# A change to a kernel

A Trainium2 kernel in raw Bass. Each change is traced through the code before it is run; then its result is given, and at the end why.

## The inputs

From the reference program:

~~~python
kernel_name = 'mk_seq_postln_d1_jaxref_r4_e7b352'
~~~

The reference program's inputs, by name, type and shape:

~~~text
L0_attn_x: float32 [1, 4096, 256]
L0_attn_time_decay: float32 [256]
L0_attn_time_first: float32 [256]
L0_attn_time_mix_k: float32 [1, 1, 256]
L0_attn_time_mix_v: float32 [1, 1, 256]
L0_attn_time_mix_r: float32 [1, 1, 256]
L0_attn_Wk: float32 [256, 256]
L0_attn_Wv: float32 [256, 256]
L0_attn_Wr: float32 [256, 256]
L0_attn_Wo: float32 [256, 256]
L0_ffn_w_gate: int32 [768, 256]
L0_ffn_w_up: int32 [768, 256]
L0_ffn_w_down: int32 [256, 768]
~~~

## The kernel

This version passes the check below. Parts that the changes do not touch are left out, as marked.

~~~python
import concourse.bass as bass
from concourse import mybir
from contextlib import ExitStack
def rwkv_swiglu_kernel(nc: bass.Bass, xT: bass.AP, x: bass.AP, params: bass.AP, wk: bass.AP, wv: bass.AP,
                       wr: bass.AP, wo: bass.AP, wg: bass.AP, wu: bass.AP, wd: bass.AP, out: bass.AP):
    f32 = mybir.dt.float32
    f32r = mybir.dt.float32r
    i32 = mybir.dt.int32
    ALU = mybir.AluOpType
    ACT = mybir.ActivationFunctionType
    P = 128
    T, C = x.shape
    H = wd.shape[0]
    N = 512
    NC = T // N + 1
    CH = C // P
    NT = N // P
    NM = H // P
    NP = NM - 2
    NH = 3
    SCALE = 1.0 / 127.0
    EPS = 1e-5
    EXACT = 4096.0
    START = -1e38
    DECAY, FIRST, MIX = 0, 1, 2
    K, V, R = range(3)
    IN_NEW, IN_OLD, OUT = range(3)
    NW = 3
    CAP = 30.0
# ... lines 30 to 33 left out
    with ctx:
        def sb(name, shape, dt=f32):
            return ctx.enter_context(nc.sbuf_tensor(name, shape, dt))
        def ps(name, shape):
            return ctx.enter_context(nc.psum_tensor(name, shape, f32))
        def sem(name):
            return ctx.enter_context(nc.semaphore(name))
        xt = sb("xt", [P, CH, N + 1])
# ... lines 42 to 47 left out
        wkT = sb("wkT", [P, CH, C])
        wrT = sb("wrT", [P, CH, C])
        wvT = sb("wvT", [P, CH, C])
# ... lines 51 to 62 left out
        out_of_range = sb("out_of_range", [P, 1])
        ones = sb("ones", [P, 1])
        zeros = sb("zeros", [P, C])
        wide = sb("wide", [1, 1], i32)
# ... lines 67 to 69 left out
        pmax = sb("pmax", [P, CH, N + 1])
        state = sb("state", [P, 2, CH, N + 1])
# ... lines 72 to 78 left out
        res1 = sb("res1", [P, NT, C])
        stats1 = sb("stats1", [P, NT, 6])
        mv1 = sb("mv1", [P, NT, 2])
        lnv1 = sb("lnv1", [P, NT])
        rstd1 = sb("rstd1", [P, NT])
        shift1 = sb("shift1", [P, NT])
        x1 = sb("x1", [P, NT, C])
# ... lines 86 to 103 left out
        bank_a = ps("bank_a", [P, 2, N])
        bank_b = ps("bank_b", [P, 2, N])
        bank_c = ps("bank_c", [P, 2, N])
        bank_d = ps("bank_d", [P, 2, N])
# ... lines 108 to 135 left out
        out_of_range_total = sem("out_of_range_total")
        wide_ready = sem("wide_ready")
        num_ready_dve = sem("num_ready_dve")
        dx0_ready = sem("dx0_ready")
        kv0_mixed = sem("kv0_mixed")
        r0_scaled = sem("r0_scaled")
        r0_mixed = sem("r0_mixed")
        dx_ready = sem("dx_ready")
        dx_scaled = sem("dx_scaled")
        mixed = sem("mixed")
        k_ready = sem("k_ready")
        r_ready = sem("r_ready")
        v_ready = sem("v_ready")
        pmax_carried = sem("pmax_carried")
        pmax_ready = sem("pmax_ready")
        gap_ready = sem("gap_ready")
        args_ready = sem("args_ready")
        out_arg_ready = sem("out_arg_ready")
        wts_ready = sem("wts_ready")
        state_carried = sem("state_carried")
# ... lines 156 to 159 left out
        num_parts = sem("num_parts")
        ln_ready = sem("ln_ready")
        rec_ready = sem("rec_ready")
        recv_ready = sem("recv_ready")
        gated = sem("gated")
        rwkv_ready = sem("rwkv_ready")
# ... lines 166 to 170 left out
        rstd1_ready = sem("rstd1_ready")
        shift1_ready = sem("shift1_ready")
        x1_ready = sem("x1_ready")
        x1T_ready = sem("x1T_ready")
        x1hi_ready = sem("x1hi_ready")
# ... lines 176 to 193 left out
        def first(c):
            return isinstance(c, int) and c == 0
        def last(c):
            return isinstance(c, int) and c == NC - 1
        def steps(c):
            return N // 2 if isinstance(c, int) and c in (0, NC - 1) else N
        def start(c):
            return 0 if first(c) else c * N - N // 2
        def x1_of(c):
            return x1_last if last(c) else x1
        def gate_bank(c):
            return bank_c if last(c) else bank_a
        def up_bank(c):
            return bank_d if last(c) else bank_b
        def halved(c):
            return N // steps(c)
        def mixes(c):
            return (c - 2) * (3 * CH) + CH
        def place(c, i):
            return (1, 0, 2)[i] if isinstance(c, int) and c == 2 else i
        @block.sync
        def _(sp):
            def rows(c):
                return bass.ds(0 if first(c) else c * NT - NT // 2, steps(c) // P)
            def load_xt(c):
                if isinstance(c, int) and c == 2:
                    sp.wait_ge(v_ready, 2 * CH)
                if not (isinstance(c, int) and c == 1):
                    sp.wait_ge(mixed, mixes(c))
                sp.dma_start(xt[:, :, 0:steps(c) + 1],
                             xT_v[:, :, bass.ds(start(c), steps(c) + 1)]).then_inc(xt_in, 16)
            def load_xrow(c):
                if not first(c):
                    sp.wait_ge(res1_ready, c * 2)
                sp.dma_start(xrow[:, 0:steps(c) // P, :],
                             x_v[:, rows(c), :]).then_inc(xrow_in, 16)
            def store(c):
                sp.wait_ge(y_ready, c * NT + NT)
                sp.dma_start(out_v[:, rows(c), :], y[:, 0:steps(c) // P, :]).then_inc(stored, 16)
            def store_half(c, b):
                sp.wait_ge(y_ready, c * NT + 2 * b + 2)
                sp.dma_start(out_v[:, bass.ds(c * NT - NT // 2 + 2 * b, 2), :],
                             y[:, 2 * b:2 * b + 2, :]).then_inc(stored, 16)
# ... lines 237 to 271 left out
        def _(pool):
            def diff(c, h):
                if h == 0:
                    pool.wait_ge(xt_in, c * 16)
                n = steps(c)
                nc.gpsimd.tensor_tensor(dx[:, h, 0:n], xt[:, h, 1:n + 1], xt[:, h, 0:n],
                                        ALU.subtract).then_inc(dx_ready, 1)
            def mixing(c, s, i, h):
                pool.wait_ge(dx_scaled, (c - 1) * (3 * CH) + (place(c, i) * CH + h + 1))
                n = steps(c)
                nc.gpsimd.tensor_tensor(mix[:, s, i, h, 0:n], mix[:, s, i, h, 0:n], xt[:, h, 0:n],
                                        ALU.add).then_inc(mixed, 1)
            def den_sum(c, h):
                pool.wait_ge(bb_ready, c * CH + (h + 1))
                pool.wait_ge(rwkv_ready, c)
                n = steps(c)
                nc.gpsimd.tensor_tensor(den[:, h, 0:n], wts[:, OUT, h, 0:n], state[:, 1, h, 0:n],
                                        ALU.add).then_inc(den_ready, 1)
            def out_arg(c, h):
                pool.wait_ge(gap_ready, c * CH + (h + 1))
                n = steps(c)
                nc.gpsimd.tensor_scalar(wts[:, OUT, h, 0:n], gap[:, h, 0:n], par[:, FIRST, h:h + 1], CAP, ALU.add,
                                        ALU.min).then_inc(out_arg_ready, 1)
            def low_part(c, m):
                pool.wait_ge(hhi_ready, c * NM + (m + 1))
                if not first(c):
                    pool.wait_ge(ffn_ready, c * 2)
                n = steps(c)
                nc.gpsimd.tensor_tensor(hlo[:, m, 0:n], hid[:, m % NH, 0:n], hhi[:, m, 0:n].bitcast(f32),
                                        ALU.subtract).then_inc(hlo_ready, 1)
            def mix_chunk(c, s, which=range(3)):
                for i in which:
                    for h in range(CH):
                        mixing(c, s, i, h)
            def diffs(c):
                for h in range(CH):
                    diff(c, h)
            def round_(j, s, ffn, ahead):
                if not last(j):
                    den_sum(j, 0)
                    den_sum(j, 1)
                if ffn:
                    for m in range(NP):
                        low_part(j - 1, m)
                if j == 1:
                    mix_chunk(2, 0, [R])
                if ahead:
                    pool.wait_ge(rwkv_ready, j + 1)
                    diffs(j + 2)
                    if j > 1:
                        mix_chunk(j + 2, s)
                if not last(j):
                    out_arg(j + 1, 0)
                    out_arg(j + 1, 1)
                if j == 1:
                    mix_chunk(3, s)
            nc.gpsimd.memset(ident[:, :], 0.0).then_inc(ident_zero, 1)
            pool.wait_ge(ident_zero, 1)
            nc.gpsimd.affine_select(out=ident[:, :], in_=ident[:, :], compare_op=ALU.not_equal, fill=1.0, base=0,
                                    pattern=[[-1, P]], channel_multiplier=1).then_inc(ident_ready, 1)
            for h in range(CH):
                pool.wait_ge(r0_scaled, h + 1)
                nc.gpsimd.tensor_tensor(mix0[:, R, h, :], mix0[:, R, h, :], xt0[:, h, 0:steps(0)],
                                        ALU.add).then_inc(r0_mixed, 1)
            pool.wait_ge(par_in, 16)
            out_arg(0, 0)
            diffs(1)
            out_arg(0, 1)
            for w_out, w_int, w_in, w_ready in ((wg_r, wg_i, wg_in, wg_ready), (wu_r, wu_i, wu_in, wu_ready),
                                                (wd_r, wd_i, wd_in, wd_ready)):
                pool.wait_ge(w_in, 16)
                nc.gpsimd.tensor_copy(w_out[:, :, :], w_int[:, :, :]).then_inc(w_ready, 1)
            mix_chunk(1, 1, [R])
            out_arg(1, 0)
            out_arg(1, 1)
            diffs(2)
            mix_chunk(2, 0, [V, K])
            pool.wait_ge(wide_ready, 1)
            any_wide = pool.value_load(wide[0:1, 0:1], min_val=0, max_val=1)
            with pool.If(any_wide == 1):
                pool.wait_ge(squares_ready, 6)
                pool.wait_ge(wg_ready, 1)
                pool.wait_ge(wu_ready, 1)
                for w_int, w_f32 in ((wg_i, wg_f), (wu_i, wu_f), (wd_i, wd_f)):
                    nc.gpsimd.tensor_copy(w_f32, w_int[:, :, :]).then_inc(ffn_w_f32_ready, 1)
            round_(1, 1, True, True)
            round_(2, 0, True, True)
# ... lines 359 to 365 left out
        def _(sc):
            def weight(c, i, h):
# ... lines 368 to 372 left out
                nc.scalar.activation(wts[:, i, h, 0:n], wts[:, i, h, 0:n], ACT.Exp,
                                     scale=-1.0 if i == IN_OLD else 1.0).then_inc(wts_ready, 1)
            def scale_dx(c, s, i, h):
                sc.wait_ge(dx_ready, (c - 1) * CH + (h + 1))
                if not (isinstance(c, int) and c < 3):
                    sc.wait_ge([k_ready, v_ready, r_ready][i], (c - 1) * CH)
                n = steps(c)
                nc.scalar.activation(mix[:, s, i, h, 0:n], dx[:, h, 0:n], ACT.Copy,
                                     scale=par[:, MIX + i, h:h + 1]).then_inc(dx_scaled, 1)
            def scale_chunk(c, s, which=range(3)):
                for i in which:
                    for h in range(CH):
                        scale_dx(c, s, i, h)
            def norm1(c):
                if first(c) or last(c):
                    return
                sc.wait_ge(shift1_ready, c)
                sc.wait_ge(x1T_ready, c * CH)
                sc.wait_ge(res2_ready, c * 2)
                for q in range(steps(c) // P):
                    nc.scalar.activation(x1_of(c)[:, q, :], res1[:, q, :], ACT.Identity, bias=shift1[:, q:q + 1],
                                         scale=rstd1[:, q:q + 1]).then_inc(x1_ready, halved(c))
            def norm2(c, rows):
                if 0 in rows:
                    sc.wait_ge(shift2_ready, c + 1)
                    if not first(c):
                        sc.wait_ge(stored, c * 16)
                for q in rows:
                    nc.scalar.activation(y[:, q, :], res2[:, q, :], ACT.Identity, bias=shift2[:, q:q + 1],
                                         scale=rstd2[:, q:q + 1]).then_inc(y_ready, halved(c))
            def log_den(c):
                sc.wait_ge(den_ready, c * CH + CH)
                n = steps(c)
                nc.scalar.activation(den[:, :, 0:n], den[:, :, 0:n], ACT.Ln, scale=2.0).then_inc(ln_ready, 1)
            def reciprocal(c):
                sc.wait_ge(ln_ready, c + 1)
                n = steps(c)
                nc.scalar.activation(den[:, :, 0:n], den[:, :, 0:n], ACT.Exp, scale=-1.0).then_inc(rec_ready, 1)
            def receptance(c):
                sc.wait_ge(r_ready, c * CH + CH)
                if not first(c):
                    sc.wait_ge(gated, c)
                n = steps(c)
                nc.scalar.activation(recv[:, :, 0:n], bank_c[:, :, 0:n], ACT.Tanh, scale=0.5).then_inc(recv_ready, 1)
            def rstd(c, mv, lnv, rs, mv_ready, lnv_ready, rstd_ready):
                sc.wait_ge(mv_ready, c * NT + NT)
                nt = steps(c) // P
                nc.scalar.activation(lnv[:, 0:nt], mv[:, 0:nt, 1], ACT.Ln, bias=eps[:, 0:1]).then_inc(lnv_ready, 1)
                sc.wait_ge(lnv_ready, c + 1)
                nc.scalar.activation(rs[:, 0:nt], lnv[:, 0:nt], ACT.Exp, scale=-0.5).then_inc(rstd_ready, 1)
            def x1_high(c, h):
                sc.wait_ge(x1T_ready, c * CH + (h + 1))
                if not first(c):
                    sc.wait_ge(up_ready, c * NM)
                n = steps(c)
                nc.scalar.activation(x1hi[:, h, 0:n], bank_b[:, h, 0:n], ACT.Copy).then_inc(x1hi_ready, 1)
            def silu(c, m):
                sc.wait_ge(gate_ready, c * NM + (m + 1))
                if not (first(c) and m < 2):
                    sc.wait_ge(hid_ready, c * NM + (m - 1))
                n = steps(c)
                nc.scalar.activation(act[:, m % 2, 0:n], gate_bank(c)[:, m % 2, 0:n], ACT.Silu,
                                     scale=SCALE).then_inc(act_ready, 1)
            def hid_high(c, m):
                sc.wait_ge(hid_ready, c * NM + (m + 1))
                if not first(c):
                    sc.wait_ge(ffn_ready, c * 2)
                n = steps(c)
                nc.scalar.activation(hhi[:, m, 0:n], hid[:, m % NH, 0:n], ACT.Copy).then_inc(hhi_ready, 1)
            def round_(j, s, ahead, nxt):
                sc.preload_act_table_set("silu_and_others")
                row_at = {1: 0, 2: 1, 3: 2, 4: 3} if not (isinstance(j, int) and j < 2) else {}
                for m in range(NM):
                    silu(j - 1, m)
                    if m == 0 and not (isinstance(j, int) and j == 1):
                        receptance(j)
                    if m == 3:
                        hid_high(j - 1, m - 1)
                    if m in row_at and row_at[m] < steps(j - 2) // P:
                        norm2(j - 2, [row_at[m]])
                    if m not in (0, 3) and not (last(j) and m == NM - 1):
                        hid_high(j - 1, m - 1)
                if isinstance(j, int) and j == 1:
                    receptance(1)
                sc.preload_act_table_set("natural_log_exp_and_others")
                log_den(j)
                if not last(j):
                    hid_high(j - 1, NM - 1)
                reciprocal(j)
                if last(j):
                    hid_high(j - 1, NM - 2)
                    hid_high(j - 1, NM - 1)
                if isinstance(j, int) and j == 1:
                    scale_chunk(2, 0, [R])
                    first_norm(j, nxt)
                    scale_chunk(3, s)
                    return
                if ahead:
                    scale_chunk(j + 2, s)
                first_norm(j, nxt)
            def first_norm(j, nxt):
                rstd(j, mv1, lnv1, rstd1, mv1_ready, lnv1_ready, rstd1_ready)
                if first(j):
                    scale_chunk(1, 1, [R])
                    x1_high(0, 0)
                    x1_high(0, 1)
                    weights(1, 0)
                    weights(1, 1)
                    scale_chunk(2, 0, [V, K])
                    return
                norm1(j)
                if not first(j) and not last(j):
                    rstd(j - 1, mv2, lnv2, rstd2, mv2_ready, lnv2_ready, rstd2_ready)
                if nxt and not first(j):
                    weights(j + 1, 0, range(2))
                x1_high(j, 0)
                x1_high(j, 1)
                if nxt and not first(j):
                    weights(j + 1, 0, [OUT])
                if nxt:
                    weights(j + 1, 1)
            def range_check(n, i):
                w_int, w_in, half = ((wg_i, wg_in, 1), (wu_i, wu_in, 1), (wd_i, wd_in, NM // 2))[n]
                sc.wait_ge(w_in, 16)
                if n + i > 0:
                    sc.wait_ge(squares_ready, 2 * n + i)
                w_half = w_int[:, i * half:(i + 1) * half, :].rearrange("p a b -> p (a b)")
                nc.scalar.activation(y[:, :, :].rearrange("p a b -> p (a b)")[:, 0:H], w_half, ACT.Square,
                                     scale=1.0 / EXACT,
                                     accum_out=squares[:, 2 * n + i:2 * n + i + 1]).then_inc(squares_ready, 1)
            def weights(c, h, which=range(NW)):
                for i in which:
                    weight(c, i, h)
            nc.scalar.dma_start(par[:, :, :], params).then_inc(par_in, 16)
            nc.scalar.dma_start(wvT[:, :, :], wv.rearrange("(h p) d -> p h d", p=P)).then_inc(wv_in, 16)
            nc.scalar.dma_start(wrT[:, :, :], wr.rearrange("(h p) d -> p h d", p=P)).then_inc(wr_in, 16)
            sc.preload_act_table_set("exp_and_others")
            sc.wait_ge(par_in, 16)
            nc.scalar.activation(decay[:, :], par[:, DECAY, :], ACT.Exp).then_inc(decay_exp, 1)
            for h in range(CH):
                sc.wait_ge(dx0_ready, h + 1)
                nc.scalar.activation(mix0[:, R, h, :], dx0[:, h, :], ACT.Copy,
                                     scale=par[:, MIX + R, h:h + 1]).then_inc(r0_scaled, 1)
            weights(0, 0)
            scale_chunk(1, 1, [K])
            range_check(0, 0)
            weights(0, 1)
            receptance(0)
            sc.preload_act_table_set("natural_log_exp_and_others")
            range_check(0, 1)
            scale_chunk(1, 1, [V])
            range_check(1, 0)
            log_den(0)
            reciprocal(0)
            range_check(1, 1)
            range_check(2, 0)
            range_check(2, 1)
            first_norm(0, True)
            round_(1, 1, True, True)
            round_(2, 0, True, True)
            with sc.Fori(3, NC - 2, 2) as j:
                round_(j, 1, True, True)
                round_(j + 1, 0, True, True)
            round_(NC - 2, 1, False, True)
# ... lines 537 to 543 left out
            sc.preload_act_table_set("natural_log_exp_and_others")
            rstd(NC - 2, mv2, lnv2, rstd2, mv2_ready, lnv2_ready, rstd2_ready)
            norm2(NC - 2, range(NT))
            rstd(NC - 1, mv2, lnv2, rstd2, mv2_ready, lnv2_ready, rstd2_ready)
        @block.vector
        def _(dve):
            def carry_max(c):
                if first(c):
                    return
                n = steps(c - 1)
                nc.vector.tensor_copy(pmax[:, :, 0:1], pmax[:, :, n:n + 1]).then_inc(pmax_carried, 1)
            def running_max(c, h):
                dve.wait_ge(k_ready, c * CH + (h + 1))
                if not first(c):
                    dve.wait_ge(pmax_carried, c)
                n = steps(c)
                nc.vector.tensor_tensor_scan(pmax[:, h, 1:n + 1], neg_decay[:, h:h + 1].broadcast_to([P, n]),
                                             bank_a[:, h, 0:n], pmax[:, h, 0:1], ALU.add,
                                             ALU.max).then_inc(pmax_ready, 1)
            def gaps(c, h):
                dve.wait_ge(pmax_ready, c * CH + (h + 1))
                n = steps(c)
                nc.vector.tensor_tensor(gap[:, h, 0:n], bank_a[:, h, 0:n], pmax[:, h, 0:n],
                                        ALU.subtract).then_inc(gap_ready, 1)
            def exp_args(c, h):
                dve.wait_ge(gap_ready, c * CH + (h + 1))
                n = steps(c)
                for i in (IN_NEW, IN_OLD):
                    nc.vector.tensor_scalar(wts[:, i, h, 0:n], gap[:, h, 0:n], decay[:, h:h + 1], 0.0, ALU.add,
                                            ALU.max if i == IN_OLD else ALU.min).then_inc(args_ready, 1)
            def weights_there(c, h):
                dve.wait_ge(wts_ready, c * (NW * CH) + (NW * h + NW))
            def carry_state(c):
                if first(c):
                    return
                n = steps(c - 1)
                nc.vector.tensor_copy(state[:, :, :, 0:1], state[:, :, :, n:n + 1]).then_inc(state_carried, 1)
            def scan_bb(c, h):
                weights_there(c, h)
                if not first(c):
                    dve.wait_ge(state_carried, c)
                n = steps(c)
                nc.vector.tensor_tensor_scan(state[:, 1, h, 1:n + 1], wts[:, IN_OLD, h, 0:n], wts[:, IN_NEW, h, 0:n],
                                             state[:, 1, h, 0:1], ALU.mult, ALU.add).then_inc(bb_ready, 1)
            def new_kv(c, h):
                dve.wait_ge(v_ready, c * CH + (h + 1))
                n = steps(c)
                nc.vector.tensor_tensor(kv[:, h, 0:n], wts[:, IN_NEW, h, 0:n], bank_d[:, h, 0:n],
                                        ALU.mult).then_inc(kv_ready, 1)
            def scan_aa(c, h):
                dve.wait_ge(kv_ready, c * CH + (h + 1))
                n = steps(c)
                nc.vector.tensor_tensor_scan(state[:, 0, h, 1:n + 1], wts[:, IN_OLD, h, 0:n], kv[:, h, 0:n],
                                             state[:, 0, h, 0:1], ALU.mult, ALU.add).then_inc(aa_ready, 1)
            def den_sum(c):
                dve.wait_ge(bb_ready, c * CH + CH)
                if not first(c):
                    dve.wait_ge(rwkv_ready, c)
                n = steps(c)
                nc.vector.tensor_tensor(den[:, :, 0:n], wts[:, OUT, :, 0:n], state[:, 1, :, 0:n],
                                        ALU.add).then_inc(den_ready, CH)
            def num_new(c):
                dve.wait_ge(aa_ready, c * CH + CH)
                n = steps(c)
                nc.vector.tensor_tensor(kv[:, :, 0:n], wts[:, OUT, :, 0:n], bank_d[:, :, 0:n],
                                        ALU.mult).then_inc(num_parts, 1)
            def numerator(c):
                dve.wait_ge(num_parts, c + 1)
                dve.wait_ge(aa_ready, c * CH + CH)
                n = steps(c)
                nc.vector.tensor_tensor(num[:, :, 0:n], kv[:, :, 0:n], state[:, 0, :, 0:n],
                                        ALU.add).then_inc(num_ready_dve, 1)
            def gate_num(c):
                dve.wait_ge(num_ready_dve, c + 1)
                dve.wait_ge(recv_ready, c + 1)
                n = steps(c)
                nc.vector.scalar_tensor_tensor(out=num[:, :, 0:n], in0=recv[:, :, 0:n], scalar=1.0, in1=num[:, :, 0:n],
# ... lines 621 to 634 left out
            def mean_var(c, stats, mv, mv_ready):
                for q in range(steps(c) // P):
                    nc.vector.bn_aggr(mv[:, q, :], stats[:, q, :]).then_inc(mv_ready, halved(c))
# ... lines 638 to 646 left out
            def norm_rows(c, out, res, mv, rs, rstd_ready, ready, count):
                dve.wait_ge(rstd_ready, c + 1)
                for q in range(steps(c) // P):
                    nc.vector.tensor_scalar(out[:, q, :], res[:, q, :], mv[:, q, 0:1], rs[:, q:q + 1],
                                            ALU.subtract, ALU.mult).then_inc(ready, count)
            def shift_rows1(c):
                dve.wait_ge(rstd1_ready, c + 1)
                nt = steps(c) // P
                nc.vector.scalar_tensor_tensor(out=shift1[:, 0:nt], in0=mv1[:, 0:nt, 0], scalar=-1.0, in1=rstd1[:, 0:nt],
                                               op0=ALU.mult, op1=ALU.mult).then_inc(shift1_ready, 1)
            def x1_low(c, h):
                dve.wait_ge(x1hi_ready, c * CH + (h + 1))
                if not first(c):
                    dve.wait_ge(up_ready, c * NM)
                n = steps(c)
                nc.vector.tensor_tensor(x1lo[:, h, 0:n], bank_b[:, h, 0:n], x1hi[:, h, 0:n].bitcast(f32),
                                        ALU.subtract).then_inc(x1lo_ready, 1)
# ... lines 664 to 673 left out
            def low_part(c, m):
                dve.wait_ge(hhi_ready, c * NM + (m + 1))
                if not first(c):
                    dve.wait_ge(ffn_ready, c * 2)
                n = steps(c)
                nc.vector.tensor_tensor(hlo[:, m, 0:n], hid[:, m % NH, 0:n], hhi[:, m, 0:n].bitcast(f32),
                                        ALU.subtract).then_inc(hlo_last_ready, 1)
            def residual2(c, banks=range(2)):
                if not first(c) and not last(c):
                    dve.wait_ge(y_ready, c * NT)
                for b in banks:
                    dve.wait_ge(ffn_ready, c * 2 + halved(c) * (b + 1))
                    nc.vector.scalar_tensor_tensor(out=(res2_last if last(c) else res2)[:, 2 * b:2 * b + 2, :], in0=ffn[:, 2 * b:2 * b + 2, :],
                                                   scalar=SCALE * SCALE, in1=x1_of(c)[:, 2 * b:2 * b + 2, :],
                                                   op0=ALU.mult, op1=ALU.add).then_inc(res2_ready, halved(c))
# ... lines 689 to 693 left out
            def round_(j, ffn, nxt):
# ... lines 695 to 729 left out
                    residual2(j - 1, [0])
                    x1_low(j, 0)
                    x1_low(j, 1)
                    residual2(j - 1, [1])
                    return
                if first(j):
                    carry_max(1)
                    running_max(1, 0)
                    norm_stats1(0)
                    running_max(1, 1)
                    gaps(1, 0)
                    norm_rows(0, x1, res1, mv1, rstd1, rstd1_ready, x1_ready, halved(0))
                    gaps(1, 1)
                    range_flag()
                    exp_args(1, 0)
                    wide_flag()
                    exp_args(1, 1)
                    x1_low(0, 0)
                    x1_low(0, 1)
                    begin_recurrence(1)
                    return
                residual2(j - 1, range(2 // halved(j - 1)))
                row_stats(j - 1, res2, stats2, res2_ready, stats2_ready)
                dve.wait_ge(stats2_ready, (j - 1) * NT + NT)
                residual1_stats(j)
                dve.wait_ge(stats1_ready, j * NT + NT)
                carry_max(j + 1)
                mean_var(j, stats1, mv1, mv1_ready)
                mean_var(j - 1, stats2, mv2, mv2_ready)
                running_max(j + 1, 0)
                shift_rows1(j)
                running_max(j + 1, 1)
                gaps(j + 1, 0)
# ... lines 763 to 768 left out
            def range_flag():
                dve.wait_ge(squares_ready, 6)
                nc.vector.tensor_reduce(squares_max[:, :], squares[:, :], mybir.AxisListType.X,
                                        ALU.max).then_inc(squares_max_ready, 1)
                dve.wait_ge(squares_max_ready, 1)
                nc.vector.tensor_scalar(out_of_range[:, :], squares_max[:, :], 1.0, None,
                                        ALU.is_gt).then_inc(out_of_range_ready, 1)
            def wide_flag():
                dve.wait_ge(out_of_range_total, 1)
                nc.vector.tensor_scalar(wide[:, :], bank_c[0:1, 0, 0:1], 1.0, None, ALU.min).then_inc(wide_ready, 1)
            def begin_recurrence(c):
                carry_state(c)
                scan_bb(c, 0)
                new_kv(c, 0)
            def norm_stats1(c):
                residual1_stats(c)
                dve.wait_ge(stats1_ready, c * NT + NT)
                mean_var(c, stats1, mv1, mv1_ready)
# ... lines 787 to 789 left out
            nc.vector.memset(pmax[:, :, 0:1], START)
            nc.vector.memset(state[:, :, :, 0:1], 0.0).then_inc(consts_ready, 1)
            def mix0_step(i, h):
                dve.wait_ge(dx0_ready, h + 1)
# ... lines 794 to 805 left out
            dve.wait_ge(decay_exp, 1)
            nc.vector.tensor_scalar(neg_decay[:, :], decay[:, :], -1.0, None, ALU.mult).then_inc(decay_ready, 1)
            dve.wait_ge(consts_ready, 1)
            dve.wait_ge(decay_ready, 1)
            for h in range(CH):
                running_max(0, h)
                gaps(0, h)
                exp_args(0, h)
            round_(0, False, True)
            round_(1, True, True)
            round_(2, True, True)
            with dve.Fori(3, NC - 2) as j:
                round_(j, True, True)
            round_(NC - 2, True, True)
            round_(NC - 1, True, False)
            for m in range(NM):
                product(NC - 1, m)
                if m in (1, 2, 3, 4):
# ... lines 824 to 835 left out
        def _(pe):
            def keep_warm(bank, times):
                for _ in range(times):
                    nc.tensor.matmul(bank[:, 0, 0:C], zeros[:, 0:P], zeros[:, :], start=True, stop=True)
            def project(c, s, i, halves=range(CH)):
                w, bank, ready = ((wkT, bank_a, k_ready), (wvT, bank_d, v_ready), (wrT, bank_c, r_ready))[i]
                if first(c):
                    mixed0 = r0_mixed if i == R else kv0_mixed
                    before = 0 if i == R else i * CH
                    pe.wait_ge(mixed0, before + 1)
                elif isinstance(c, int) and c == 1:
                    pe.wait_ge(mixed, CH)
                else:
                    pe.wait_ge(mixed, mixes(c) + (place(c, i) + 1) * CH)
                n = steps(c)
                mixed_x = mix0 if first(c) else mix[:, s]
                if not first(c):
                    if i == K:
                        pe.wait_ge(gap_ready, c * CH)
                        if not (isinstance(c, int) and c < 2):
                            pe.wait_ge(res2_ready, (c - 1) * 2)
                    elif i == V:
                        pe.wait_ge(num_parts, c)
                for d in halves:
                    if i == R and not first(c):
                        pe.wait_ge(recv_ready, c)
                    for h in range(CH):
                        if first(c) and d == 0 and h > 0:
                            pe.wait_ge(mixed0, before + h + 1)
                        mm = nc.tensor.matmul(bank[:, d, 0:n], w[:, h, d * P:(d + 1) * P], mixed_x[:, i, h, 0:n],
                                              start=(h == 0), stop=(h == CH - 1))
                    mm.then_inc(ready, 1)
            def project_last_step(i, halves=range(CH)):
                w, bank = ((wkT, bank_a), (wvT, bank_d))[i]
                pe.wait_ge(xt_in, 16)
                if i == K:
                    pe.wait_ge(gap_ready, CH)
                else:
                    pe.wait_ge(num_parts, 1)
                for d in halves:
                    for h in range(CH):
                        nc.tensor.matmul(bank[:, d, :], w[:, h, d * P:(d + 1) * P], xt[:, h, 0:N],
                                         start=(h == 0), stop=False)
            def project_change(i):
                w, bank, ready = ((wkT, bank_a, k_ready), (wvT, bank_d, v_ready))[i]
                for d in range(CH):
                    for h in range(CH):
                        pe.wait_ge(dx_scaled, i * CH + h + 1)
                        mm = nc.tensor.matmul(bank[:, d, :], w[:, h, d * P:(d + 1) * P], mix[:, 1, i, h, :],
                                              start=False, stop=(h == CH - 1))
                    mm.then_inc(ready, 1)
            def attention_out(c):
                pe.wait_ge(rwkv_ready, c + 1)
                if not first(c):
                    pe.wait_ge(hid_ready, c * NM)
# ... lines 891 to 896 left out
            def transpose_x1(c):
                pe.wait_ge(x1_ready, c * NT + NT)
                for h in range(CH):
                    for q in range(steps(c) // P):
                        mm = nc.tensor.transpose(bank_b[:, h, q * P:(q + 1) * P], x1_of(c)[:, q, h * P:(h + 1) * P],
                                                 ident[:, :])
                    mm.then_inc(x1T_ready, 1)
# ... lines 904 to 925 left out
            def down(c, tiles, full):
                w = wd_f if full else wd_r
                if 0 in tiles:
                    if last(c):
                        pe.wait_ge(res2_ready, c * 2)
                    else:
                        pe.wait_ge(act_ready, c * NM + NM)
                for m in tiles:
                    pe.wait_ge(hhi_ready, c * NM + (m + 1))
                    if m < NP:
                        pe.wait_ge(hlo_ready, c * NP + (m + 1))
                    else:
                        pe.wait_ge(hlo_last_ready, c * (NM - NP) + (m - NP + 1))
                    for q in range(steps(c) // P):
                        for part in (hhi, hlo):
                            hp = part[:, m, q * P:(q + 1) * P]
                            mm = nc.tensor.matmul(ffn[:, q, :], hp.bitcast(f32) if full else hp, w[:, m, :],
                                                  start=(m == 0 and q % 2 == 0 and part is hhi),
                                                  stop=(m == NM - 1 and part is hlo), skip_group_check=True)
                        if m == NM - 1 and q % 2 == 1:
                            mm.then_inc(ffn_ready, halved(c))
            def ffn_products(j, full):
                if full:
                    pe.wait_ge(ffn_w_f32_ready, 3)
                gate_up(j - 1, range(2), full)
                gate_up(j - 1, range(2, NM), full)
                if last(j):
                    down(j - 1, range(NM // 2), full)
                    attention_out(j)
                    down(j - 1, range(NM // 2, NM), full)
                elif isinstance(j, int) and j == 1:
                    project(1, 1, R)
                    down(0, range(3), full)
                    project(2, 0, V)
                    down(0, range(3, NM), full)
                else:
                    down(j - 1, range(NM), full)
            def round_(j, s, ffn, nxt, full=False):
                if ffn:
                    ffn_products(j, full)
                if first(j):
                    project_last_step(K)
                    project_change(K)
                    project_last_step(V, [0])
                    pe.wait_ge(wo_in, 16)
                if not last(j):
                    attention_out(j)
                if first(j):
                    project_last_step(V, [1])
                    project_change(V)
                if nxt and not first(j):
                    project(j + 1, s, K)
                    if not (isinstance(j, int) and j == 1):
                        project(j + 1, s, V)
                if last(j + 1):
                    project(j + 1, s, R)
                if isinstance(j, int) and j == 1:
                    project(j + 1, s, R, [0])
                if first(j):
                    pe.wait_ge(ident_ready, 1)
                if last(j):
                    pe.wait_ge(recv_ready, NC)
                    keep_warm(bank_c, 2)
                transpose_x1(j)
                if first(j):
                    pe.wait_ge(recv_ready, 1)
                    pe.wait_ge(out_of_range_ready, 1)
                    nc.tensor.matmul(bank_c[0:1, 0, 0:1], ones[:, :], out_of_range[:, :],
                                     start=True, stop=True).then_inc(out_of_range_total, 1)
                    pe.wait_ge(wide_ready, 1)
                if nxt and not first(j) and not last(j + 1):
                    project(j + 1, s, R, [1] if isinstance(j, int) and j == 1 else range(CH))
            pe.wait_ge(zeros_ready, 1)
            keep_warm(bank_c, 4)
# ... lines 1000 to 1023 left out
def kernel(**inputs):
# ... lines 1025 to 1042 left out
    args = [nc.dram_tensor(k, v.shape, mybir.dt.from_np(v.dtype), kind="ExternalInput").ap()
            for k, v in arrays.items()]
    out = nc.dram_tensor("out", x.shape, mybir.dt.float32, kind="ExternalOutput").ap()
# ... lines 1046 to 1049 left out
~~~

## The check

Each version is built for the chip and then run in the instruction-level simulator with its race detector on. The run must end, and the outputs must be finite and agree with the reference within bounds. A version can fail by a data race, a semaphore race, a deadlock, NaN or inf, wrong values, a read of memory that it has not written, or a refusal by the build. The simulator fills memory that was never written with NaN and refuses most reads of bytes that still belong to an earlier tile.

## Change 1, to the kernel above

~~~diff
--- before.py
+++ after.py
@@ -140,6 +140,7 @@
         kv0_mixed = sem("kv0_mixed")
         r0_scaled = sem("r0_scaled")
         r0_mixed = sem("r0_mixed")
+        last_steps_done = sem("last_steps_done")
         dx_ready = sem("dx_ready")
         dx_scaled = sem("dx_scaled")
         mixed = sem("mixed")
@@ -207,8 +208,6 @@
             return bank_d if last(c) else bank_b
         def halved(c):
             return N // steps(c)
-        def mixes(c):
-            return (c - 2) * (3 * CH) + CH
         def place(c, i):
             return (1, 0, 2)[i] if isinstance(c, int) and c == 2 else i
         @block.sync
@@ -217,9 +216,9 @@
                 return bass.ds(0 if first(c) else c * NT - NT // 2, steps(c) // P)
             def load_xt(c):
                 if isinstance(c, int) and c == 2:
-                    sp.wait_ge(v_ready, 2 * CH)
-                if not (isinstance(c, int) and c == 1):
-                    sp.wait_ge(mixed, mixes(c))
+                    sp.wait_ge(last_steps_done, 1)
+                elif not (isinstance(c, int) and c == 1):
+                    sp.wait_ge(mixed, (c - 2) * (3 * CH))
                 sp.dma_start(xt[:, :, 0:steps(c) + 1],
                              xT_v[:, :, bass.ds(start(c), steps(c) + 1)]).then_inc(xt_in, 16)
             def load_xrow(c):
@@ -283,6 +282,7 @@
                                         ALU.add).then_inc(mixed, 1)
             def den_sum(c, h):
                 pool.wait_ge(bb_ready, c * CH + (h + 1))
+                pool.wait_ge(wts_ready, c * (NW * CH) + (NW * h + NW))
                 pool.wait_ge(rwkv_ready, c)
                 n = steps(c)
                 nc.gpsimd.tensor_tensor(den[:, h, 0:n], wts[:, OUT, h, 0:n], state[:, 1, h, 0:n],
@@ -292,6 +292,14 @@
                 n = steps(c)
                 nc.gpsimd.tensor_scalar(wts[:, OUT, h, 0:n], gap[:, h, 0:n], par[:, FIRST, h:h + 1], CAP, ALU.add,
                                         ALU.min).then_inc(out_arg_ready, 1)
+            def carry_max(c):
+                pool.wait_ge(gap_ready, (c - 1) * CH + CH)
+                n = steps(c - 1)
+                nc.gpsimd.tensor_copy(pmax[:, :, 0:1], pmax[:, :, n:n + 1]).then_inc(pmax_carried, 1)
+            def carry_state(c):
+                pool.wait_ge(num_ready_dve, c)
+                n = steps(c - 1)
+                nc.gpsimd.tensor_copy(state[:, :, :, 0:1], state[:, :, :, n:n + 1]).then_inc(state_carried, 1)
             def low_part(c, m):
                 pool.wait_ge(hhi_ready, c * NM + (m + 1))
                 if not first(c):
@@ -312,9 +320,13 @@
                     den_sum(j, 1)
                 if ffn:
                     for m in range(NP):
+                        if m == 2 and j == 1:
+                            mix_chunk(2, 0, [V])
                         low_part(j - 1, m)
                 if j == 1:
-                    mix_chunk(2, 0, [R])
+                    mix_chunk(2, 0, [K, R])
+                if not last(j):
+                    carry_state(j + 1)
                 if ahead:
                     pool.wait_ge(rwkv_ready, j + 1)
                     diffs(j + 2)
@@ -323,6 +335,8 @@
                 if not last(j):
                     out_arg(j + 1, 0)
                     out_arg(j + 1, 1)
+                    if not last(j + 1):
+                        carry_max(j + 2)
                 if j == 1:
                     mix_chunk(3, s)
             nc.gpsimd.memset(ident[:, :], 0.0).then_inc(ident_zero, 1)
@@ -337,15 +351,18 @@
             out_arg(0, 0)
             diffs(1)
             out_arg(0, 1)
+            carry_max(1)
+            pool.wait_ge(rwkv_ready, 1)
             for w_out, w_int, w_in, w_ready in ((wg_r, wg_i, wg_in, wg_ready), (wu_r, wu_i, wu_in, wu_ready),
                                                 (wd_r, wd_i, wd_in, wd_ready)):
                 pool.wait_ge(w_in, 16)
                 nc.gpsimd.tensor_copy(w_out[:, :, :], w_int[:, :, :]).then_inc(w_ready, 1)
-            mix_chunk(1, 1, [R])
             out_arg(1, 0)
             out_arg(1, 1)
+            carry_max(2)
+            carry_state(1)
+            pool.wait_ge(dx_scaled, 3 * CH)
             diffs(2)
-            mix_chunk(2, 0, [V, K])
             pool.wait_ge(wide_ready, 1)
             any_wide = pool.value_load(wide[0:1, 0:1], min_val=0, max_val=1)
             with pool.If(any_wide == 1):
@@ -384,9 +401,9 @@
                     for h in range(CH):
                         scale_dx(c, s, i, h)
             def norm1(c):
-                if first(c) or last(c):
+                if last(c):
                     return
-                sc.wait_ge(shift1_ready, c)
+                sc.wait_ge(shift1_ready, c + 1)
                 sc.wait_ge(x1T_ready, c * CH)
                 sc.wait_ge(res2_ready, c * 2)
                 for q in range(steps(c) // P):
@@ -444,16 +461,16 @@
                 row_at = {1: 0, 2: 1, 3: 2, 4: 3} if not (isinstance(j, int) and j < 2) else {}
                 for m in range(NM):
                     silu(j - 1, m)
-                    if m == 0 and not (isinstance(j, int) and j == 1):
+                    if m == 0:
                         receptance(j)
+                    if m in (1, 2) and isinstance(j, int) and j == 1:
+                        scale_dx(2, 0, V, m - 1)
                     if m == 3:
                         hid_high(j - 1, m - 1)
                     if m in row_at and row_at[m] < steps(j - 2) // P:
                         norm2(j - 2, [row_at[m]])
                     if m not in (0, 3) and not (last(j) and m == NM - 1):
                         hid_high(j - 1, m - 1)
-                if isinstance(j, int) and j == 1:
-                    receptance(1)
                 sc.preload_act_table_set("natural_log_exp_and_others")
                 log_den(j)
                 if not last(j):
@@ -463,7 +480,7 @@
                     hid_high(j - 1, NM - 2)
                     hid_high(j - 1, NM - 1)
                 if isinstance(j, int) and j == 1:
-                    scale_chunk(2, 0, [R])
+                    scale_chunk(2, 0, [K, R])
                     first_norm(j, nxt)
                     scale_chunk(3, s)
                     return
@@ -472,24 +489,15 @@
                 first_norm(j, nxt)
             def first_norm(j, nxt):
                 rstd(j, mv1, lnv1, rstd1, mv1_ready, lnv1_ready, rstd1_ready)
-                if first(j):
-                    scale_chunk(1, 1, [R])
-                    x1_high(0, 0)
-                    x1_high(0, 1)
-                    weights(1, 0)
-                    weights(1, 1)
-                    scale_chunk(2, 0, [V, K])
-                    return
                 norm1(j)
                 if not first(j) and not last(j):
                     rstd(j - 1, mv2, lnv2, rstd2, mv2_ready, lnv2_ready, rstd2_ready)
-                if nxt and not first(j):
+                if nxt:
                     weights(j + 1, 0, range(2))
                 x1_high(j, 0)
                 x1_high(j, 1)
-                if nxt and not first(j):
+                if nxt:
                     weights(j + 1, 0, [OUT])
-                if nxt:
                     weights(j + 1, 1)
             def range_check(n, i):
                 w_int, w_in, half = ((wg_i, wg_in, 1), (wu_i, wu_in, 1), (wd_i, wd_in, NM // 2))[n]
@@ -514,19 +522,21 @@
                 nc.scalar.activation(mix0[:, R, h, :], dx0[:, h, :], ACT.Copy,
                                      scale=par[:, MIX + R, h:h + 1]).then_inc(r0_scaled, 1)
             weights(0, 0)
+            weights(0, 1, range(2))
             scale_chunk(1, 1, [K])
-            range_check(0, 0)
-            weights(0, 1)
+            weights(0, 1, [OUT])
             receptance(0)
             sc.preload_act_table_set("natural_log_exp_and_others")
+            scale_chunk(1, 1, [V])
+            range_check(0, 0)
             range_check(0, 1)
-            scale_chunk(1, 1, [V])
-            range_check(1, 0)
             log_den(0)
             reciprocal(0)
+            range_check(1, 0)
             range_check(1, 1)
             range_check(2, 0)
             range_check(2, 1)
+            scale_chunk(1, 1, [R])
             first_norm(0, True)
             round_(1, 1, True, True)
             round_(2, 0, True, True)
@@ -547,11 +557,6 @@
             rstd(NC - 1, mv2, lnv2, rstd2, mv2_ready, lnv2_ready, rstd2_ready)
         @block.vector
         def _(dve):
-            def carry_max(c):
-                if first(c):
-                    return
-                n = steps(c - 1)
-                nc.vector.tensor_copy(pmax[:, :, 0:1], pmax[:, :, n:n + 1]).then_inc(pmax_carried, 1)
             def running_max(c, h):
                 dve.wait_ge(k_ready, c * CH + (h + 1))
                 if not first(c):
@@ -572,12 +577,7 @@
                     nc.vector.tensor_scalar(wts[:, i, h, 0:n], gap[:, h, 0:n], decay[:, h:h + 1], 0.0, ALU.add,
                                             ALU.max if i == IN_OLD else ALU.min).then_inc(args_ready, 1)
             def weights_there(c, h):
-                dve.wait_ge(wts_ready, c * (NW * CH) + (NW * h + NW))
-            def carry_state(c):
-                if first(c):
-                    return
-                n = steps(c - 1)
-                nc.vector.tensor_copy(state[:, :, :, 0:1], state[:, :, :, n:n + 1]).then_inc(state_carried, 1)
+                dve.wait_ge(wts_ready, c * (NW * CH) + (NW * h + 2))
             def scan_bb(c, h):
                 weights_there(c, h)
                 if not first(c):
@@ -597,6 +597,7 @@
                                              state[:, 0, h, 0:1], ALU.mult, ALU.add).then_inc(aa_ready, 1)
             def den_sum(c):
                 dve.wait_ge(bb_ready, c * CH + CH)
+                dve.wait_ge(wts_ready, c * (NW * CH) + NW * CH)
                 if not first(c):
                     dve.wait_ge(rwkv_ready, c)
                 n = steps(c)
@@ -604,6 +605,7 @@
                                         ALU.add).then_inc(den_ready, CH)
             def num_new(c):
                 dve.wait_ge(aa_ready, c * CH + CH)
+                dve.wait_ge(wts_ready, c * (NW * CH) + NW * CH)
                 n = steps(c)
                 nc.vector.tensor_tensor(kv[:, :, 0:n], wts[:, OUT, :, 0:n], bank_d[:, :, 0:n],
                                         ALU.mult).then_inc(num_parts, 1)
@@ -733,17 +735,16 @@
                     residual2(j - 1, [1])
                     return
                 if first(j):
-                    carry_max(1)
                     running_max(1, 0)
+                    running_max(1, 1)
                     norm_stats1(0)
-                    running_max(1, 1)
                     gaps(1, 0)
-                    norm_rows(0, x1, res1, mv1, rstd1, rstd1_ready, x1_ready, halved(0))
+                    shift_rows1(0)
                     gaps(1, 1)
+                    exp_args(1, 0)
                     range_flag()
-                    exp_args(1, 0)
+                    exp_args(1, 1)
                     wide_flag()
-                    exp_args(1, 1)
                     x1_low(0, 0)
                     x1_low(0, 1)
                     begin_recurrence(1)
@@ -753,7 +754,6 @@
                 dve.wait_ge(stats2_ready, (j - 1) * NT + NT)
                 residual1_stats(j)
                 dve.wait_ge(stats1_ready, j * NT + NT)
-                carry_max(j + 1)
                 mean_var(j, stats1, mv1, mv1_ready)
                 mean_var(j - 1, stats2, mv2, mv2_ready)
                 running_max(j + 1, 0)
@@ -775,9 +775,8 @@
                                         ALU.is_gt).then_inc(out_of_range_ready, 1)
             def wide_flag():
                 dve.wait_ge(out_of_range_total, 1)
-                nc.vector.tensor_scalar(wide[:, :], bank_c[0:1, 0, 0:1], 1.0, None, ALU.min).then_inc(wide_ready, 1)
+                nc.vector.tensor_scalar(wide[:, :], bank_b[0:1, 1, C:C + 1], 1.0, None, ALU.min).then_inc(wide_ready, 1)
             def begin_recurrence(c):
-                carry_state(c)
                 scan_bb(c, 0)
                 new_kv(c, 0)
             def norm_stats1(c):
@@ -814,7 +813,7 @@
             round_(0, False, True)
             round_(1, True, True)
             round_(2, True, True)
-            with dve.Fori(3, NC - 2) as j:
+            for j in range(3, NC - 2):
                 round_(j, True, True)
             round_(NC - 2, True, True)
             round_(NC - 1, True, False)
@@ -843,10 +842,8 @@
                     mixed0 = r0_mixed if i == R else kv0_mixed
                     before = 0 if i == R else i * CH
                     pe.wait_ge(mixed0, before + 1)
-                elif isinstance(c, int) and c == 1:
-                    pe.wait_ge(mixed, CH)
                 else:
-                    pe.wait_ge(mixed, mixes(c) + (place(c, i) + 1) * CH)
+                    pe.wait_ge(mixed, (c - 2) * (3 * CH) + (place(c, i) + 1) * CH)
                 n = steps(c)
                 mixed_x = mix0 if first(c) else mix[:, s]
                 if not first(c):
@@ -866,18 +863,22 @@
                                               start=(h == 0), stop=(h == CH - 1))
                     mm.then_inc(ready, 1)
             def project_last_step(i, halves=range(CH)):
-                w, bank = ((wkT, bank_a), (wvT, bank_d))[i]
+                w, bank = ((wkT, bank_a), (wvT, bank_d), (wrT, bank_c))[i]
                 pe.wait_ge(xt_in, 16)
                 if i == K:
                     pe.wait_ge(gap_ready, CH)
+                elif i == V:
+                    pe.wait_ge(num_parts, 1)
                 else:
-                    pe.wait_ge(num_parts, 1)
+                    pe.wait_ge(recv_ready, 1)
                 for d in halves:
                     for h in range(CH):
-                        nc.tensor.matmul(bank[:, d, :], w[:, h, d * P:(d + 1) * P], xt[:, h, 0:N],
-                                         start=(h == 0), stop=False)
+                        mm = nc.tensor.matmul(bank[:, d, :], w[:, h, d * P:(d + 1) * P], xt[:, h, 0:N],
+                                              start=(h == 0), stop=False)
+                if i == V and halves[-1] == CH - 1:
+                    mm.then_inc(last_steps_done, 1)
             def project_change(i):
-                w, bank, ready = ((wkT, bank_a, k_ready), (wvT, bank_d, v_ready))[i]
+                w, bank, ready = ((wkT, bank_a, k_ready), (wvT, bank_d, v_ready), (wrT, bank_c, r_ready))[i]
                 for d in range(CH):
                     for h in range(CH):
                         pe.wait_ge(dx_scaled, i * CH + h + 1)
@@ -954,7 +955,6 @@
                     attention_out(j)
                     down(j - 1, range(NM // 2, NM), full)
                 elif isinstance(j, int) and j == 1:
-                    project(1, 1, R)
                     down(0, range(3), full)
                     project(2, 0, V)
                     down(0, range(3, NM), full)
@@ -966,6 +966,7 @@
                 if first(j):
                     project_last_step(K)
                     project_change(K)
+                    project_last_step(R)
                     project_last_step(V, [0])
                     pe.wait_ge(wo_in, 16)
                 if not last(j):
@@ -988,9 +989,10 @@
                     keep_warm(bank_c, 2)
                 transpose_x1(j)
                 if first(j):
-                    pe.wait_ge(recv_ready, 1)
+                    project_change(R)
+                    pe.wait_ge(gap_ready, 2 * CH)
                     pe.wait_ge(out_of_range_ready, 1)
-                    nc.tensor.matmul(bank_c[0:1, 0, 0:1], ones[:, :], out_of_range[:, :],
+                    nc.tensor.matmul(bank_a[0:1, 0, 0:1], ones[:, :], out_of_range[:, :],
                                      start=True, stop=True).then_inc(out_of_range_total, 1)
                     pe.wait_ge(wide_ready, 1)
                 if nxt and not first(j) and not last(j + 1):
~~~

### Trace

1. The diff, in order.
   - New semaphore `last_steps_done`. `mixes` is removed, so `mixed` no longer counts chunk 1.
   - `load_xt`: chunk 2 waits on `last_steps_done`, later chunks on `(c - 2) * (3 * CH)`.
   - Pool: `den_sum` gains a `wts_ready` wait. `carry_max` and `carry_state` move here from the vector engine. The mixes of chunk 2 move, and chunk 1's R mix is dropped.
   - Scalar engine: `norm1(0)` now runs. `receptance(1)`, `scale_chunk`, `range_check` and `weights` are reordered.
   - Vector engine: `weights_there` waits for two weights per half. `den_sum` and `num_new` gain waits. Round 0 is reordered. `wide_flag` reads `bank_b[0:1, 1, C:C + 1]`. `Fori` becomes a Python loop.
   - PE: R of chunk 1 goes through `project_last_step(R)` and `project_change(R)` in `bank_c`. The range matmul writes `bank_a[0:1, 0, 0:1]` after `gap_ready` 2*CH.

2. `load_xt(2)` overwrites `xt` of chunk 1. Could a reader still be active? The PE readers are the K, R and V calls of `project_last_step`. The increment sits on the last matmul of V with `halves` `[1]`; the call with `[0]` has `halves[-1]` = 0 and does not increment. The Trainium skill's TensorE page says matmuls complete in program order, so K and R are finished as well. The Pool reader is `diffs(1)`. Taking CH = 2, `project_change(K)` waits on `dx_scaled` 1 and 2, which need `dx_ready` 1 and 2, and it is issued before the V step. Both `diff` calls are therefore done.

3. `mixed` without chunk 1: chunk 2 gives 1..6. `project(2, 0, V)` waits (0+1)*2 = 2, K waits 4 and R waits 6. Pool mixes V, then K, then R, matching `place` = (1, 0, 2). Chunk 3 starts at 6, and `load_xt(3)` waits 6. The counts agree.

4. `dx_scaled` for chunk 1: the scalar engine scales K, V, R, giving 1..6. `project_change(R)` waits 5 and 6. Pool waits 3*CH = 6 before `diffs(2)` overwrites `dx`. For chunk 2, V is scaled first inside the `silu` loop at m = 1 and 2, then K and R. `mixing(2, 0, V, 0)` waits 6+1 and K waits 6+3. These match.

5. The carries on Pool: does round 0 lock up? `carry_max(1)` waits `gap_ready` 2, after `gaps(0)` has read `pmax` column 0, and stands before `pool.wait_ge(rwkv_ready, 1)`. `running_max(1, 0)` waits `pmax_carried` 1 and `k_ready` 3, which `project_change(K)` gives. `carry_max(2)` waits `gap_ready` 4, from `gaps(1, 1)`, which follows `shift_rows1(0)`. That needs `rstd1_ready` 1. The scalar engine reaches `rstd` after the range checks, which need only loaded weights and earlier squares; `mv1_ready` reaches 4 from `norm_stats1(0)`, placed before. `carry_state(1)` waits `num_ready_dve` 1, and `scan_bb(1, 0)` waits `state_carried` 1 after `wide_flag`. The vector work up to `wide_flag` needs nothing from `carry_state`. The beginning of the vector `round_` is left out and is not guessed at.

6. `weights_there`: for c = 0 the scalar order is h0 items 0, 1, 2, then h1 items 0, 1, then OUT. The counts are 3, 5 and 6. `scan_bb(0, 0)` waits 2 and `scan_bb(0, 1)` waits 5. OUT is protected by the 6 in `den_sum` and `num_new`. For c = 1, `weights(1, 0, range(2))` gives 8, OUT gives 9, and `weights(1, 1)` gives 12; the waits are 8 and 11. `weight` itself is partly left out.

7. `norm1(0)` waits `shift1_ready` 1, from `shift_rows1(0)`; its other two waits are for 0. Its two rows each add `halved(0)` = 2 to `x1_ready`, and `transpose_x1(0)` waits 4. `project_last_step(R)` waits `recv_ready` 1, so `receptance(0)` has finished reading `bank_c`. Before `receptance(0)` the scalar engine needs only `par_in`, `dx0_ready` 2, chunk 0 weights and `dx_ready` 2. PE can proceed.

8. The range test. PE waits `gap_ready` 4, so `gaps(1)` has finished reading `bank_a`. It then waits `out_of_range_ready` 1, which `range_flag` gives before `wide_flag`, and runs
   `nc.tensor.matmul(bank_a[0:1, 0, 0:1], ones[:, :], out_of_range[:, :],`
   The output is partition 0, half 0, column 0 of `bank_a`. The increment of `out_of_range_total` lets `wide_flag` go on, which then reads
   `bank_b[0:1, 1, C:C + 1]`.
   This is another tensor: half 1, column C. Does anything put the sum there? `bank_a` and `bank_b` are separate `psum_tensor` allocations, so the matmul does not.

9. Who else could have written `bank_b[0, 1, C]` by then? With NT = 4 rows and each pair of rows filling one bank (`start` at `q % 2 == 0` in `down`), C = 256 and CH = 2. `transpose_x1(0)` loops q over `steps(0) // P` = 2 and so writes columns 0..255 in each half; column 256 of half 1 lies one past its end. `keep_warm` writes half 0, columns 0..255 only. `gate_up(0)`, which uses `bank_b` for up products, comes in round 1, after PE's `wide_ready` wait. `attention_out` is partly left out. `residual1_stats`, its consumer, is left out too. Chunk 0 has 256 rows, so two row tiles of 256 columns, which fill one bank if packed as `ffn` is; half 1 would not be needed. On the printed lines that element has no writer before the read.

10. What follows from the read? The simulator holds NaN in never-written memory, and the written bits of PSUM are followed. If the read were allowed, `min` with 1.0 of a NaN would be converted to int32 in `wide`, and `value_load` with `min_val=0, max_val=1` would act on it. A flag of 1 would merely choose the fp32 weights, and 0 might also give good values, so the output alone need not show the fault. The read of unwritten bytes is the first event.

11. A second exposure at the same line: `x1_high(0, 1)` on the scalar engine reads `bank_b[:, 1, 0:256]` after `x1T_ready` 2, with nothing to order it against `wide_flag`. Both are in the same bank and quadrant. The Trainium skill's PSUM page counts ScalarE read against VectorE read as a collision. It depends on timing: `wide_flag` waits for PE and the range matmul, while `x1_high` follows the transposes directly.

12. The remaining places. The unrolled vector loop runs the same j values with the same absolute wait counts. `carry_state(j + 1)` follows Pool's `den_sum(j)` and waits for `numerator(j)`, so the vector engine's readers of `state` are done. `receptance(1)` waits `r_ready` 4, given by `project_change(R)` in round 0, and `gated` 1.

13. Weighing: the orderings traced close. The mismatch between the matmul's `bank_a` element and the `bank_b` element read in `wide_flag` is certain on every schedule, and it occurs in round 0. The bank conflict is only possible. The forecast is a read of PSUM that was never written; a NaN report on that read is the nearest alternative.

Verdict before the run: it reads memory that it has not written, or goes out of bounds (chance of passing: 4 in 100).

### Result

The version failed with a data race.

~~~text
PsumBankConflict: PSUM bank conflict (core 0): DVE READ(bank_b) and the earlier Activation READ(bank_b) both use PSUM bank 3, partitions 0-31, and nothing orders them: the earlier instruction is Activation instruction #35 and engine DVE is only synchronized with Activation instructions through #31.
Prior Instruction I-604 : ACT Activation wait:S[x1T_ready]>=2 out=[dt.float32r@x1hi_set+512:[[1024, 128], [1, 256]]] in=[dt.float32@bank_b_set+512:[[1024, 128], [1, 256]], 0, 1, 0] func=ActivationFunctionType.Copy  update:S[x1hi_ready]++1
Current Instruction I-1410 : DVE TensorScalarPtr wait:S[out_of_range_total]>=1 out=[dt.int32@wide_set:[[1, 1], [1, 1]]] in=[dt.float32@bank_b_set+768:[[1024, 1], [1, 1]], 1] op0=AluOpType.min reverse0=False op1=AluOpType.bypass reverse1=False apply_transpose=False is_tensor_scalar_addr=False is_scalar_tensor_tensor=False is_tensor_tensor_scan=False negate_second_output=False  update:S[wide_ready]++1
~~~

## Trying a fix

Step 11 found this conflict: I-604 is `x1_high(0, 1)`, I-1410 is `wide_flag`, both reading bank 3. Its cause is step 8's mismatch: the range matmul writes `bank_a[0:1, 0, 0:1]`, whereas `wide_flag` reads `bank_b`. Reading the matmul's element cures both.

~~~diff
--- before.py
+++ after.py
@@ -776,5 +776,5 @@
             def wide_flag():
                 dve.wait_ge(out_of_range_total, 1)
-                nc.vector.tensor_scalar(wide[:, :], bank_b[0:1, 1, C:C + 1], 1.0, None, ALU.min).then_inc(wide_ready, 1)
+                nc.vector.tensor_scalar(wide[:, :], bank_a[0:1, 0, 0:1], 1.0, None, ALU.min).then_inc(wide_ready, 1)
             def begin_recurrence(c):
                 scan_bb(c, 0)
~~~

`wide_flag` now reads the sum that `out_of_range_total` announces, in a bank that the printed scalar code does not read until `silu(0, 0)`. PE waits `gap_ready` 4 before its write and `wide_ready` 1 before gate products follow. No count changes. The remaining risk is a second race hidden by the first, in the moved carries or the reordered chunk 1 and 2 work, or in a left-out user of `bank_a`. Chance of passing: 84 in 100.

The patched version passed the check.

The run confirms that the one-line patch passes, with the conflict gone and no second fault reported; the patched version was not run on a chip. It cures the fault: `wide_flag` reads the element that the range matmul writes. It adds no wait and gives up no part of the change. It does not settle whether the element read before, in half 1 of `bank_b`, had been written. No other printed place shows the same slip.

## Why change 1 failed

The rule comes from the message: a VectorE read and a ScalarE read of one PSUM bank and one 32-partition quadrant must be ordered. Before the change the matmul and `wide_flag` shared `bank_c[0:1, 0, 0:1]`. PE's wait for `recv_ready` 1 put `receptance(0)` before that write, and `out_of_range_total` passed the order on to VectorE. On a chip, the Trainium skill's PSUM page reports error 1004 and wrong data for a ScalarE and a VectorE read that overlap; whether they overlap here was not run.

The trace in hindsight. Step 11 had the exact pair, with "nothing to order it". It then went wrong with "It depends on timing", and step 13 ranked the pair below the unwritten read because the conflict "is only possible". Both treated the failure as needing the two reads to overlap in time. The check includes a race detector, and a missing order is enough. The code showed it: `wide_flag` waits only on `out_of_range_total`, none of the printed waits that PE passes between `transpose_x1(0)` and the range matmul needs `x1_high(0, 1)`, and `dve.wait_ge(x1hi_ready, ...)` stands later, in `x1_low`.

Step 10 called the unwritten read the first event, and step 13 made it the forecast. It rested on step 9, which guessed from the way `ffn` is packed that `attention_out` does not need half 1, although that function is not fully printed. The message reports no such read, so it stays unproved. The mismatch that step 8 found is real, and the patched version does not have it.

To carry over. When a change moves a PSUM read or write to another bank, list every other engine's reads and writes of that bank and quadrant, and find the wait, or the chain of waits, that orders each pair. Reads against reads count, and a missing order should be ranked as a failure whatever the likely timing.
